# A change to a kernel

A Trainium2 kernel in raw Bass for eight cores. Each change is traced through the code before it is run; then its result is given, and at the end why.

## The inputs

From the reference program:

~~~python
kernel_name = 'mk_recurrent_d2_jaxref_1024_9b3c95'
~~~

The reference program's inputs, by name, type and shape, before any split over the cores:

~~~text
L0_attn_x: float32 [8, 4096, 1024]
L0_attn_Wk: float32 [1024, 1024]
L0_attn_Wv: float32 [1024, 1024]
L0_attn_Wr: float32 [1024, 1024]
L0_attn_Wo: float32 [1024, 1024]
L0_attn_time_decay: float32 [1024]
L0_attn_time_first: float32 [1024]
L0_ffn_w_gate: int32 [3072, 1024]
L0_ffn_w_up: int32 [3072, 1024]
L0_ffn_w_down: int32 [1024, 3072]
L1_attn_guidance_trajectories: float32 [512, 1024]
L1_ffn_weight: float32 [1024, 1024]
~~~

## The kernel

This version passes the check below. Parts that the changes do not touch are left out, as marked.

~~~python
import contextlib
import numpy as np
import ml_dtypes
import concourse.bass as bass
import concourse.mybir as mybir
from concourse.bass_utils import run_bass_kernel_spmd
F32 = mybir.dt.float32
BF16 = mybir.dt.bfloat16
I32 = mybir.dt.int32
AF = mybir.ActivationFunctionType
ALU = mybir.AluOpType
AX = mybir.AxisListType.X
S, D, HID, G = 4096, 1024, 3072, 512
T = 512
NT = T // 128
NCH = S // T
DB = D // 128
HB = HID // 128
GB = G // 128
NU = 28
NR = 4
XO = 8
KVR_BANKS = (6, 7, 0, 1, 2, 3)
def _r(t, pat, **kw):
    return t.rearrange(pat, **kw)
def window_weights():
    W = 8
    def pw(s, k):
        if s - W + k < 0 or s < 1:
            return 0.0
        w = min(s, W)
        j = k - (W - w)
        return 0.1 + 0.9 * j / (w - 1) if w > 1 else 0.1
    mcat = np.zeros((128, 256), np.float64)
    mfirst = np.zeros((128, 128), np.float64)
    for s in range(128):
        for k in range(W):
            j = s - W + 1 + k
            if j >= 0:
                mcat[j, s] = pw(128 + s, k)
                mfirst[j, s] = pw(s, k)
            else:
                mcat[128 + j, 128 + s] = pw(128 + s, k)
    return mcat.astype(np.float32), mfirst.astype(np.float32)
def build_fused():
    nc = bass.Bass("TRN2", target_bir_lowering=False)
    def dram(name, shape, dt, kind="ExternalInput"):
        return nc.dram_tensor(name, shape, dt, kind=kind).ap()
    x_in = dram("x", [S, D], F32)
    w_kvr = dram("w_kvr", [8, 128, 3072], F32)
    w_gu = dram("w_gu", [12, 128, 4096], I32)
    w_o = dram("w_o", [2, 128, 4096], F32)
    w_d = dram("w_d", [6, 128, 4096], I32)
    td_c = dram("td_c", [128, DB], F32)
    tf_c = dram("tf_c", [128, DB], F32)
    guid_d = dram("guid", [G, D], F32)
    wlT_d = dram("wlT", [D, D], F32)
    ident_d = dram("ident", [128, 128], BF16)
    mcat_d = dram("mcat", [128, 256], F32)
    mfirst_d = dram("mfirst", [128, 128], F32)
    ones_d = dram("ones", [128, 128], F32)
    out_d = dram("out", [S, D], F32, "ExternalOutput")
    b_kvr = dram("b_kvr", [8, 128, 3072], BF16, "Internal")
    b_gu = dram("b_gu", [12, 128, 4096], BF16, "Internal")
    b_o = dram("b_o", [2, 128, 4096], BF16, "Internal")
    b_d = dram("b_d", [6, 128, 4096], BF16, "Internal")
    es = contextlib.ExitStack()
    sbt = lambda name, shape, dt: es.enter_context(nc.sbuf_tensor(name, shape, dt))
    ring = [sbt("ring%d" % i, [128, 4096], BF16) for i in range(NR)]
    xbuf = [sbt("xa", [128, NT, D], F32), sbt("xb", [128, NT, D], F32)]
    xn0T = sbt("xn0T", [128, DB, T], BF16)
    kc = [sbt("kc%d" % i, [128, T], BF16) for i in range(2)]
    kvs = sbt("kvs", [128, 8, T], BF16)
    trs = sbt("trs", [128, DB, T], BF16)
    zs = [sbt("zs%d" % i, [128, T], F32) for i in range(2)]
    wkv = [sbt("wkv%d" % i, [128, T], BF16) for i in range(2)]
    h_sb = sbt("h", [128, HB, T], BF16)
    sgt = [sbt("sgt%d" % i, [128, T], BF16) for i in range(2)]
    g0 = [sbt("g0_%d" % i, [128, T], BF16) for i in range(2)]
    t1 = [sbt("t1_%d" % i, [128, T], BF16) for i in range(2)]
    xnt = [sbt("xnt%d" % i, [128, D], BF16) for i in range(2)]
    xn1T = sbt("xn1T", [128, DB, XO + T], BF16)
    eT = sbt("eT", [128, DB, T], BF16)
    dif = sbt("dif", [128, 5, D], BF16)
    exps = [sbt("exp%d" % i, [128, G], BF16) for i in range(2)]
    gwT = sbt("gwT", [128, GB, 128], BF16)
# ... lines 87 to 119 left out
    rsum = sbt("rsum", [128, 2], F32)
    gn2 = sbt("gn2", [128, GB], F32)
    ginv = sbt("ginv", [128, GB], F32)
    aw = sbt("aw", [128, DB], F32)
    awsum = sbt("awsum", [128, 1], F32)
    scaleB = sbt("scaleB", [128, 1], F32)
    rscB = sbt("rscB", [128, 1], F32)
    stmp = sbt("stmp", [128, 1], F32)
    ps = es.enter_context(nc.psum_tensor("ps", [128, 8, 512], F32))
    pt = [es_bank for es_bank in (ps[:, 4, :].bitcast(BF16), ps[:, 5, :].bitcast(BF16))]
    names = ["consts", "xin00", "xin01", "xin02", "xin03", "xin10", "xin11", "xin12", "xin13",
             "cl0", "cl1", "cl2", "cl3", "ld0", "ld1", "ld2", "ld3", "wb0", "wb1", "wb2", "wb3", "st0", "st1", "stg0", "stg1",
             "x0_tp", "x1_tp", "e_tp", "k_mm", "v_mm", "r_mm", "gate_mm", "up_mm", "o_mm", "du_mm", "dn_mm",
             "den_mm", "dots_mm", "gw_mm", "num_mm", "f1_mm", "g_tp", "tot_mm",
             "apre", "k_ev", "th_ev", "x0_ev", "x1_ev", "m2_a", "w_a", "sg_a", "exp_a", "g1_a", "s_ev", "g0_a",
             "gsq_a", "abs_a", "gt_ev",
             "dpre", "bs0_d", "bn0_d", "ap0_d", "t1_d", "x1_d", "bs1_d", "bn1_d", "ap1_d", "col_d", "kv_d",
             "e_d", "dif_ev", "den_d", "mc_d", "rs_d", "mg_d", "gw_ev", "tg_d", "h_d", "scan_d", "wkv_d", "out_d",
             "gnrm_d", "asum_d", "scl_d", "wp_d", "wl_d",
             "ppre", "pstep", "r0_p", "r1_p", "mag_p", "st_p", "x2_p", "ginv_p"]
    q = {n: es.enter_context(nc.semaphore(n)) for n in names}
    xin = [[q["xin%d%d" % (b, j)] for j in range(NT)] for b in range(2)]
    cl = [q["cl%d" % i] for i in range(NR)]
    ld = [q["ld%d" % i] for i in range(NR)]
    wb = [q["wb%d" % i] for i in range(NR)]
    st = [q["st0"], q["st1"]]
    stg = [q["stg0"], q["stg1"]]
    def unit_bf(u):
        if u < 8:
            return b_kvr[u], 3072
        if u < 20:
            return b_gu[u - 8], 4096
        if u in (20, 24):
            return b_o[(u - 20) // 4], 4096
        return b_d[u - 21 if u < 24 else u - 22], 4096
    def unit_in(u):
        if u < 8:
            return w_kvr[u]
        if u < 20:
            return w_gu[u - 8]
        if u in (20, 24):
            return w_o[(u - 20) // 4]
        return w_d[u - 21 if u < 24 else u - 22]
    def wait_landed(e, c, u):
        if c == 0:
            e.wait_ge(cl[u % NR], 16 * (u // NR + 1))
        else:
            e.wait_ge(ld[u % NR], 16 * (7 * (c - 1) + u // NR + 1))
    def wait_consumed(e, n):
        c, u = n // NU, n % NU
        if u < 8:
            e.wait_ge(q["r_mm"], 8 * c + u + 1)
        elif u < 20:
            e.wait_ge(q["up_mm"], 24 * c + 2 * (u - 8) + 2)
        elif u == 20 or u == 24:
            e.wait_ge(q["o_mm"], 8 * c + u - 16)
        elif u == 23 or u == 27:
            e.wait_ge(q["dn_mm"], 8 * c + u - 19)
        else:
            e.wait_ge(q["du_mm"], 4 * c + (u - 20 if u < 24 else u - 22))
    def xtile(c, j):
        return xbuf[c % 2][:, j, :]
    def prep_src(k):
        if k < 4:
            return guid_d[k * 128:(k + 1) * 128, :]
        i = (k - 4) % 8
        return wlT_d[i * 128:(i + 1) * 128, :]
    def sp(e):
        def load_x(c, j):
            r0 = c * T + j * 128
            e.dma_start(out=xtile(c, j), in_=x_in[r0:r0 + 128, :]).then_inc(xin[c % 2][j], 16)
        def store(t):
            e.wait_ge(q["x2_p"], t + 1)
            e.dma_start(out=out_d[t * 128:(t + 1) * 128, :], in_=tg[t % 2][:]).then_inc(st[t % 2], 16)
        for j in range(NT):
            load_x(0, j)
        for dst, src in ((identb[:], ident_d), (tdc[:], td_c), (tfc[:], tf_c), (mcat[:], mcat_d),
                         (mfirst[:], mfirst_d), (onesb[:], ones_d)):
            e.dma_start(out=dst, in_=src).then_inc(q["consts"], 16)
        for j in range(NT):
            load_x(1, j)
        for u in range(NU):
            dst, cols = unit_bf(u)
            wait_landed(e, 0, u)
            e.dma_start(out=dst, in_=ring[u % NR][:, 0:cols]).then_inc(wb[u % NR], 16)
        for c in range(1, NCH):
            for u in range(NU):
                src, cols = unit_bf(u)
                if c == 1 and u < NR:
                    e.wait_ge(wb[u], 16 * 7)
                wait_consumed(e, c * NU + u - NR)
                e.dma_start(out=ring[u % NR][:, 0:cols], in_=src).then_inc(ld[u % NR], 16)
                if u in (15, 18, 21, 24):
                    i = (u - 15) // 3
                    store(4 * (c - 1) + i)
                    if c + 1 < NCH:
                        load_x(c + 1, i)
        for i in range(NT):
            store(4 * (NCH - 1) + i)
        for b in range(2):
            e.wait_ge(st[b], 16 * 16)
    def pool(e):
        steps = [0]
        def fence(ins):
            ins.then_inc(q["pstep"], 1)
            steps[0] += 1
            e.wait_ge(q["pstep"], steps[0])
        def rsqrt(dst, v, n, done):
            y, a = py_[:, 0:n], pa_[:, 0:n]
            fence(e.tensor_tensor(y, v, mhalf[:, 0:n], ALU.pow))
            fence(e.tensor_tensor(a, y, y, ALU.mult))
            fence(e.tensor_tensor(a, a, v, ALU.mult))
            fence(e.tensor_scalar(a, a, -0.5, 1.5, ALU.mult, ALU.add))
            ins = e.tensor_tensor(dst, y, a, ALU.mult)
            if done is None:
                fence(ins)
            else:
                ins.then_inc(q[done], 1)
        def cast(u):
            _, cols = unit_bf(u)
            if u >= NR:
                wait_consumed(e, u - NR)
                e.wait_ge(wb[u % NR], 16 * (u // NR))
            e.dma_start(out=ring[u % NR][:, 0:cols], in_=unit_in(u)).then_inc(cl[u % NR], 16)
        def ln0_rstd(c, j):
            e.wait_ge(q["bn0_d"], 4 * c + j + 1)
            fence(e.tensor_scalar(pv_[:, 0:1], mv0[:, j, 1:2], 1e-5, None, ALU.add))
            rsqrt(rstd0[:, j:j + 1], pv_[:, 0:1], 1, "r0_p")
        def kvr(c):
# ... lines 249 to 254 left out
            if c > 1:
                e.wait_ge(q["den_mm"], c - 1)
                e.wait_ge(q["mg_d"], 4 * (c - 1))
                e.tensor_copy(w5[:, 0:1], w5[:, NT:NT + 1])
            e.wait_ge(q["m2_a"], 4 * c)
# ... lines 260 to 269 left out
        def ug(c):
            for i in range(NT if c > 0 else 0):
                t = 4 * (c - 1) + i
                e.wait_ge(q["tg_d"], t + 1)
                e.tensor_tensor(tg[t % 2][:], tg[t % 2][:], xtile(c - 1, i), ALU.add).then_inc(q["x2_p"], 1)
        e.memset(mhalf[:], -0.5)
# ... lines 276 to 281 left out
        for u in range(NR, NU):
# ... lines 283 to 288 left out
            if u == 23:
                for j in range(NT):
                    ln0_rstd(1, j)
        for c in range(1, NCH + 1):
            kvr(c)
            ug(c)
            if c + 1 < NCH:
                for j in range(NT):
                    ln0_rstd(c + 1, j)
    def pe(e):
        def flip(bank, src, done):
            for b in range(DB):
                m = e.transpose(pt[bank][:, b * 128:(b + 1) * 128], src(b), identb[:])
            m.then_inc(q[done], 1)
        def x0_flip(c, j):
            e.wait_ge(q["ap0_d"], 4 * c + j + 1)
            if j >= 2:
                e.wait_ge(q["x0_ev"], 4 * c + j - 1)
            elif c == 1:
                e.wait_ge(q["scl_d"], 3)
                e.wait_ge(q["gt_ev"], 4)
            elif c > 1:
                e.wait_ge(q["gw_ev"], 4 * (c - 2) + j + 3)
            flip(j % 2, lambda b: xnt[j % 2][:, b * 128:(b + 1) * 128], "x0_tp")
        def x1_flip(c, j):
            e.wait_ge(q["ap1_d"], 4 * c + j + 1)
            if j >= 2:
                e.wait_ge(q["x1_ev"], 4 * c + j - 1)
            elif c + 1 < NCH:
                e.wait_ge(q["x0_ev"], 4 * (c + 1) + j + 3)
            else:
                e.wait_ge(q["gw_ev"], 4 * (c - 1) + j + 3)
            flip(j % 2, lambda b: xnt[j % 2][:, b * 128:(b + 1) * 128], "x1_tp")
        def e_flip(c, j):
            e.wait_ge(q["e_d"], 4 * c + j + 1)
            if j >= 2:
                e.wait_ge(q["dif_ev"], 4 * c + j - 1)
            else:
                e.wait_ge(q["x1_ev"], 4 * c + j + 3)
            flip(j % 2, lambda b: eT[:, b, j * 128:(j + 1) * 128], "e_tp")
        def den(c):
            e.wait_ge(q["w_a"], c + 1)
            e.wait_ge(q["dif_ev"], 4 * c + 4)
            o = ps[:, 5, 0:NT]
            if c == 0:
                e.matmul(o[:, 0:1], mfirst[:], w5[:, 1:2], start=True, stop=True)
                e.matmul(o[:, 1:NT], mcat[:, 0:128], w5[:, 2:NT + 1], start=True, stop=False)
                m = e.matmul(o[:, 1:NT], mcat[:, 128:256], w5[:, 1:NT], start=False, stop=True)
            else:
                e.matmul(o, mcat[:, 0:128], w5[:, 1:NT + 1], start=True, stop=False)
                m = e.matmul(o, mcat[:, 128:256], w5[:, 0:NT], start=False, stop=True)
            m.then_inc(q["den_mm"], 1)
        def dots(c, i):
            if i == 0:
                e.wait_ge(q["dif_ev"], 4 * c + 4)
            elif i == 1:
                e.wait_ge(q["den_d"], 2 * c + 1)
            else:
                e.wait_ge(q["gw_ev"], 4 * c + i - 1)
            for b in range(DB):
                m = e.matmul(ps[:, 4 + i % 2, :], eT[:, b, i * 128:(i + 1) * 128], guid_nT[:, b, :],
                             start=(b == 0), stop=(b == DB - 1))
            m.then_inc(q["dots_mm"], 1)
        def f1(c, i, bank):
            t = 4 * c + i
            if bank == 6:
                if i > 0:
                    e.wait_ge(q["tg_d"], t)
                else:
                    e.wait_ge(q["k_ev"], 8 * (c + 1) + 7)
                    e.wait_ge(q["kv_d"], 8 * (c + 1) + 7)
            elif i >= 2:
                e.wait_ge(q["g1_a"], t - 1)
            if c == 0 and i == 0:
                e.wait_ge(q["wl_d"], 8)
            e.wait_ge(q["x1_ev"], t + 1)
            for b in range(DB):
                for h2 in range(2):
                    m = e.matmul(ps[:, bank + h2, :], xn1T[:, b, XO + i * 128:XO + (i + 1) * 128],
                                 wl_tern[:, b, h2 * 512:(h2 + 1) * 512], start=(b == 0), stop=(b == DB - 1))
            m.then_inc(q["f1_mm"], 1)
        def gws(c, i):
            t = 4 * c + i
            e.wait_ge(q["mg_d"], t + 1)
            for gi in range(GB):
                o = ps[:, 4 + i % 2, gi * 128:(gi + 1) * 128]
                m = e.matmul(o, exps[t % 2][:, gi * 128:(gi + 1) * 128], mg[t % 2][:, 0:128],
                             start=True, stop=(t == 0))
                if t > 0:
                    m = e.matmul(o, exps[1 - t % 2][:, gi * 128:(gi + 1) * 128],
                                 mg[1 - t % 2][:, 128:256], start=False, stop=True)
            m.then_inc(q["gw_mm"], 1)
        def num(c, i, own):
            t = 4 * c + i
            if own:
                if i > 0:
                    e.wait_ge(q["tg_d"], t)
                else:
                    e.wait_ge(q["s_ev"], 8 * (c + 1))
            else:
                e.wait_ge(q["g1_a"], t + 1)
            e.wait_ge(q["mc_d"], t + 1)
            for h2 in range(2):
                e.matmul(ps[:, 6 + h2, :], mc[t % 2][:, 0:128], dif[:, t % 5, h2 * 512:(h2 + 1) * 512],
                         start=True, stop=False)
            if t > 0:
                for h2 in range(2):
                    e.matmul(ps[0:32, 6 + h2, :], mc[1 - t % 2][:, 128:160],
                             dif[:, (t - 1) % 5, h2 * 512:(h2 + 1) * 512], start=False, stop=False)
            e.wait_ge(q["gw_ev"], t + 1)
            for gi in range(GB):
                for h2 in range(2):
                    m = e.matmul(ps[:, 6 + h2, :], gwT[:, gi, :], guidb[:, gi, h2 * 512:(h2 + 1) * 512],
                                 start=False, stop=(gi == GB - 1))
            m.then_inc(q["num_mm"], 1)
        def kvr(c):
            if c == NCH:
                for j in range(NT):
                    x1_flip(c - 1, j)
                f1(c - 1, 0, 0)
                for j in range(NT):
                    e_flip(c - 1, j)
                f1(c - 1, 1, 2)
                return
            e.wait_ge(q["x0_ev"], 4 * c + 4)
            for eb in range(DB):
                wait_landed(e, c, eb)
                wv = ring[eb % NR][:, 0:3072].rearrange("p (k i e) -> p k i e", k=3, i=DB)
                for k, done, evicted in ((0, "k_mm", "k_ev"), (1, "v_mm", "kv_d"), (2, "r_mm", "th_ev")):
                    n = 3 * eb + k
                    if n >= 6:
                        e.wait_ge(q[evicted], 8 * c + eb - 1)
                    elif c > 0 and n < 2:
                        e.wait_ge(q["s_ev"], 8 * c - 1 + n)
                    elif c > 0:
                        e.wait_ge(q["g0_a"], 8 * (c - 1) + 4 + n - 1)
                    for i in range(DB):
                        m = e.matmul(ps[:, KVR_BANKS[n % 6], :], wv[:, k, i, :], xn0T[:, i, :],
                                     start=(i == 0), stop=(i == DB - 1))
                    m.then_inc(q[done], 1)
                if c > 0:
                    if eb < 2:
                        x1_flip(c - 1, 2 * eb)
                        x1_flip(c - 1, 2 * eb + 1)
                    elif eb < 4:
                        e_flip(c - 1, 2 * eb - 4)
                        e_flip(c - 1, 2 * eb - 3)
        def ug(c):
            if c == NCH:
                L = c - 1
                den(L)
                dots(L, 0)
                dots(L, 1)
                gws(L, 0)
                num(L, 0, True)
                f1(L, 2, 0)
                dots(L, 2)
                gws(L, 1)
                num(L, 1, True)
# ... lines 448 to 454 left out
            for hb in range(HB):
# ... lines 456 to 458 left out
                wv = ring[u % NR][:].rearrange("p (b k i e) -> p b k i e", b=2, k=2, i=DB)
                for k, done, evicted in ((0, "gate_mm", "sg_a"), (1, "up_mm", "h_d")):
                    if hb >= 2:
                        e.wait_ge(q[evicted], 24 * c + hb - 1)
                    elif hb == 0 and k == 0:
                        e.wait_ge(q["th_ev"], 8 * c + 7)
                    elif hb == 0:
# ... lines 466 to 499 left out
        def od(c):
            for h2 in range(2):
                u = 20 + 4 * h2
                wait_landed(e, c, u)
                if h2 == 0:
                    e.wait_ge(q["out_d"], 8 * c + 8)
                wv = ring[u % NR][:].rearrange("p (i e) -> p i e", i=DB)
                for j in range(NT):
# ... lines 508 to 510 left out
                    elif c > 0:
                        e.wait_ge(q["tg_d"], 4 * c)
                    else:
                        e.wait_ge(q["kv_d"], 7)
                        e.wait_ge(q["k_ev"], 7)
                    for i in range(DB):
                        m = e.matmul(ps[:, 6 + j % 2, :], trs[:, i, j * 128:(j + 1) * 128], wv[:, i, :],
                                     start=(i == 0), stop=(i == DB - 1))
                    m.then_inc(q["o_mm"], 1)
                if h2 == 0:
                    e.wait_ge(q["h_d"], 24 * c + 24)
                elif c + 1 < NCH:
                    x0_flip(c + 1, 3)
                for v in range(3):
# ... lines 525 to 527 left out
                    for j in range(NT):
                        if v == 0 and h2 == 1:
                            e.wait_ge(q["g0_a"], 8 * c + j + 1)
                        for b in range(8):
                            m = e.matmul(ps[:, j, :], h_sb[:, 8 * v + b, j * 128:(j + 1) * 128], wv[:, b, :],
                                         start=(v == 0 and b == 0), stop=(v == 2 and b == 7))
                        if v == 2:
                            m.then_inc(q["dn_mm"], 1)
                        elif j == NT - 1:
                            m.then_inc(q["du_mm"], 1)
                    if h2 == 0 and c + 1 < NCH:
                        x0_flip(c + 1, v)
        e.wait_ge(q["consts"], 96)
        for j in range(NT):
            x0_flip(0, j)
        for c in range(NCH + 1):
            kvr(c)
            ug(c)
            if c < NCH:
                od(c)
    def dve(e):
        def ln0_stats(c, j):
            e.wait_ge(xin[c % 2][j], 16 * (c // 2 + 1))
            e.bn_stats(bst0[:, j, 0:6], xtile(c, j)[:, 0:512])
            e.bn_stats(bst0[:, j, 6:12], xtile(c, j)[:, 512:1024]).then_inc(q["bs0_d"], 1)
            e.wait_ge(q["bs0_d"], 4 * c + j + 1)
            e.bn_aggr(mv0[:, j, :], bst0[:, j, :]).then_inc(q["bn0_d"], 1)
        def ln0_apply(c, j):
            if j >= 2:
                e.wait_ge(q["x0_tp"], 4 * c + j - 1)
            elif c == 1:
                e.wait_ge(q["g_tp"], 4)
            elif c > 1:
                e.wait_ge(q["x1_tp"], 4 * (c - 2) + j + 3)
            e.wait_ge(q["r0_p"], 4 * c + j + 1)
            e.tensor_scalar(xnt[j % 2][:], xtile(c, j), mv0[:, j, 0:1], rstd0[:, j:j + 1],
                            ALU.subtract, ALU.mult).then_inc(q["ap0_d"], 1)
        def residual(c, h2, j):
            n = 8 * c + 4 * h2 + j
            half = slice(h2 * 512, (h2 + 1) * 512)
            e.wait_ge(q["g0_a"], n + 1)
            e.wait_ge(q["s_ev"], n + 1)
            e.tensor_tensor(t1[j % 2][:], kvs[:, 4 * h2 + j, :], g0[j % 2][:], ALU.mult).then_inc(q["t1_d"], 1)
            e.wait_ge(q["t1_d"], n + 1)
            e.tensor_tensor(xtile(c, j)[:, half], xtile(c, j)[:, half], t1[j % 2][:], ALU.add
                            ).then_inc(q["x1_d"], 1)
            e.wait_ge(q["x1_d"], n + 1)
            e.bn_stats(bst1[:, j, 6 * h2:6 * h2 + 6], xtile(c, j)[:, half]).then_inc(q["bs1_d"], 1)
            if h2 == 1:
                e.wait_ge(q["bs1_d"], n + 1)
                e.bn_aggr(mv1[:, j, :], bst1[:, j, :]).then_inc(q["bn1_d"], 1)
        def ln1_apply(c, j):
            if j >= 2:
                e.wait_ge(q["x1_tp"], 4 * c + j - 1)
            elif c + 1 < NCH:
                e.wait_ge(q["x0_tp"], 4 * (c + 1) + j + 3)
            e.wait_ge(q["r1_p"], 4 * c + j + 1)
            e.tensor_scalar(xnt[j % 2][:], xtile(c, j), mv1[:, j, 0:1], rstd1[:, j:j + 1],
                            ALU.subtract, ALU.mult).then_inc(q["ap1_d"], 1)
        def diffs(c, j):
            e.wait_ge(q["x1_ev"], 4 * c + j + 1)
            a = XO + j * 128
            e.tensor_tensor(eT[:, :, j * 128:(j + 1) * 128], xn1T[:, :, a:a + 128], xn1T[:, :, a - 1:a + 127],
                            ALU.subtract).then_inc(q["e_d"], 1)
        def dif_evict(c, j):
            t = 4 * c + j
            e.wait_ge(q["e_tp"], t + 1)
            e.tensor_copy(dif[:, t % 5, :], pt[j % 2]).then_inc(q["dif_ev"], 1)
        def kv(c, eb):
            e.wait_ge(q["k_ev"], 8 * c + eb + 1)
            e.wait_ge(q["v_mm"], 8 * c + eb + 1)
            e.tensor_tensor(kvs[:, eb, :], ps[:, KVR_BANKS[(3 * eb + 1) % 6], :], kc[eb % 2][:], ALU.mult
                            ).then_inc(q["kv_d"], 1)
        def recur(c, eb):
            n = 8 * c + eb
            z = zs[eb % 2]
            e.wait_ge(q["kv_d"], n + 1)
            e.tensor_tensor_scan(z[:], dec[:, eb:eb + 1].broadcast_to([128, T]), kvs[:, eb, :],
                                 zcarry[:, eb:eb + 1], ALU.mult, ALU.add).then_inc(q["scan_d"], 1)
            e.wait_ge(q["scan_d"], n + 1)
            e.scalar_tensor_tensor(wkv[eb % 2][:, 0:1], kvs[:, eb, 0:1], eu[:, eb:eb + 1], zcarry[:, eb:eb + 1],
                                   ALU.mult, ALU.add)
            e.scalar_tensor_tensor(wkv[eb % 2][:, 1:T], kvs[:, eb, 1:T], eu[:, eb:eb + 1], z[:, 0:T - 1],
                                   ALU.mult, ALU.add).then_inc(q["wkv_d"], 1)
            e.wait_ge(q["wkv_d"], n + 1)
            e.tensor_copy(zcarry[:, eb:eb + 1], z[:, T - 1:T])
            e.wait_ge(q["th_ev"], n + 1)
            e.scalar_tensor_tensor(trs[:, eb, :], trs[:, eb, :], 1.0, wkv[eb % 2][:], ALU.add, ALU.mult
                                   ).then_inc(q["out_d"], 1)
        def window_matrix(c, i):
            t = 4 * c + i
            e.wait_ge(q["st_p"], c + 1)
            if t >= 2:
                e.wait_ge(q["num_mm"], t)
            if t == 0:
                e.tensor_scalar(mc[0][:, 128:160], mcat[:, 128:160], c1s[:, 0:1], None, ALU.mult)
                e.tensor_scalar(mc[0][:, 0:128], mfirst[:], c1s[:, 0:1], None, ALU.mult).then_inc(q["mc_d"], 1)
            else:
                e.tensor_scalar(mc[t % 2][:], mcat[:, 0:160], c1s[:, i:i + 1], None, ALU.mult).then_inc(q["mc_d"], 1)
        def softmax_matrix(c, i):
            t = 4 * c + i
            e.wait_ge(q["exp_a"], t + 1)
            e.reciprocal(rsum[:, t % 2:t % 2 + 1], sume[:, t % 2:t % 2 + 1]).then_inc(q["rs_d"], 1)
            e.wait_ge(q["rs_d"], t + 1)
            if t >= 2:
                e.wait_ge(q["gw_mm"], t)
            r, c2 = rsum[:, t % 2:t % 2 + 1], c2s[:, i:i + 1]
            if t == 0:
                e.tensor_scalar(mg[0][:, 128:256], mcat[:, 128:256], r, c2, ALU.mult, ALU.mult)
                e.tensor_scalar(mg[0][:, 0:128], mfirst[:], r, c2, ALU.mult, ALU.mult).then_inc(q["mg_d"], 1)
            else:
                e.tensor_scalar(mg[t % 2][:], mcat[:], r, c2, ALU.mult, ALU.mult).then_inc(q["mg_d"], 1)
        def gw_evict(c, i):
            t = 4 * c + i
            e.wait_ge(q["gw_mm"], t + 1)
            if t > 0:
                e.wait_ge(q["num_mm"], t)
            e.tensor_copy(gwT[:], ps[:, 4 + i % 2, :].rearrange("p (g t) -> p g t", g=GB)).then_inc(q["gw_ev"], 1)
        def window_sum(c):
            e.wait_ge(q["den_mm"], c + 1)
            e.tensor_scalar_max(rden[:], ps[:, 5, 0:NT], 1e-8).then_inc(q["den_d"], 1)
            e.wait_ge(q["den_d"], 2 * c + 1)
            e.reciprocal(rden[:], rden[:]).then_inc(q["den_d"], 1)
        def trajectory(c, i):
            t = 4 * c + i
            e.wait_ge(q["num_mm"], t + 1)
            e.wait_ge(q["g1_a"], t + 1)
            e.wait_ge(q["den_d"], 2 * c + 2)
            if t >= 2:
                e.wait_ge(st[t % 2], 16 * (t // 2))
            e.scalar_tensor_tensor(tg[t % 2][:], _r(ps[:, 6:8, :], "p a b -> p (a b)"), rden[:, i:i + 1], g1[:],
                                   ALU.mult, ALU.mult).then_inc(q["tg_d"], 1)
        def kvr(c):
            if c > 0:
                L = c - 1
                if L > 0:
                    e.tensor_copy(xn1T[:, :, XO - 1:XO], xn1T[:, :, XO + T - 1:XO + T]).then_inc(q["col_d"], 1)
                for j in range(3):
                    residual(L, 1, j)
                ln1_apply(L, 0)
                residual(L, 1, 3)
                ln1_apply(L, 1)
            if c == NCH:
                ln1_apply(L, 2)
                ln1_apply(L, 3)
                for j in range(NT):
                    diffs(L, j)
                for j in range(NT):
                    dif_evict(L, j)
                return
            if c == 0:
                for eb in range(DB):
                    kv(c, eb)
                return
            kv(c, 0)
            ln1_apply(L, 2)
            ln1_apply(L, 3)
            diffs(L, 0)
            diffs(L, 1)
            kv(c, 1)
            diffs(L, 2)
            diffs(L, 3)
            kv(c, 2)
            dif_evict(L, 0)
            dif_evict(L, 1)
            kv(c, 3)
            dif_evict(L, 2)
            dif_evict(L, 3)
            for eb in range(4, DB):
                kv(c, eb)
        def ug(c):
            L = c - 1
            if c == NCH:
                window_matrix(L, 0)
                window_sum(L)
                for i in range(NT):
                    softmax_matrix(L, i)
                    gw_evict(L, i)
                    if i + 1 < NT:
                        window_matrix(L, i + 1)
                    trajectory(L, i)
                return
            for hb in range(HB):
                n = 24 * c + hb
                e.wait_ge(q["sg_a"], n + 1)
                e.wait_ge(q["up_mm"], n + 1)
                e.tensor_tensor(h_sb[:, hb, :], ps[:, (2 * hb + 1) % 4, :], sgt[hb % 2][:], ALU.mult
                                ).then_inc(q["h_d"], 1)
                if hb % 2 == 0 and hb < 16:
                    recur(c, hb // 2)
                if c > 0:
                    i, at = hb // 6, hb % 6
                    if hb == 0:
                        window_sum(L)
                    if at == 0:
                        window_matrix(L, i)
                    elif at == 1:
                        softmax_matrix(L, i)
                    elif at == 3:
                        gw_evict(L, i)
                    elif at == 4:
                        trajectory(L, i)
                else:
                    prep(hb)
        def prep(hb):
            if 1 <= hb < 5:
# ... lines 734 to 739 left out
                else:
                    e.wait_ge(q["x0_tp"], gi + 3)
                e.tensor_scalar(xnt[gi % 2][:], tg[gi % 2][:], ginv[:, gi:gi + 1], None, ALU.mult
                                ).then_inc(q["gnrm_d"], 1)
# ... lines 744 to 754 left out
            elif 14 <= hb < 22:
# ... lines 756 to 759 left out
                e.tensor_scalar(wl_tern[:, i, :], w, rscB[:, 0:1], 0.5, ALU.mult, ALU.is_gt)
                e.tensor_scalar(dif[:, i % 2, :], w, rscB[:, 0:1], -0.5, ALU.mult, ALU.is_lt).then_inc(q["wp_d"], 1)
                e.wait_ge(q["wp_d"], i + 1)
                e.tensor_tensor(wl_tern[:, i, :], wl_tern[:, i, :], dif[:, i % 2, :], ALU.subtract).then_inc(q["wl_d"], 1)
        def od(c):
            if c + 1 < NCH:
# ... lines 766 to 773 left out
            residual(c, 0, 1)
            if c + 1 < NCH:
                ln0_apply(c + 1, 3)
            residual(c, 0, 2)
# ... lines 778 to 786 left out
        e.wait_ge(q["consts"], 96)
        for c in range(NCH + 1):
            kvr(c)
            ug(c)
            if c < NCH:
                od(c)
    def act(e):
        def x0_evict(c, j):
            e.wait_ge(q["x0_tp"], 4 * c + j + 1)
            e.copy(xn0T[:, :, j * 128:(j + 1) * 128], _r(pt[j % 2], "p (i t) -> p i t", i=DB)
                   ).then_inc(q["x0_ev"], 1)
        def x1_evict(c, j):
            e.wait_ge(q["x1_tp"], 4 * c + j + 1)
            if j == 3 and c > 0:
                e.wait_ge(q["col_d"], c)
            a = XO + j * 128
            e.copy(xn1T[:, :, a:a + 128], _r(pt[j % 2], "p (i t) -> p i t", i=DB)).then_inc(q["x1_ev"], 1)
        def square(c, j):
            t = 4 * c + j
            e.wait_ge(q["dif_ev"], t + 1)
            if j == 0 and c > 0:
                e.wait_ge(q["st_p"], c)
                e.wait_ge(q["tg_d"], 4 * c)
            if t > 0:
                e.wait_ge(q["m2_a"], t)
            e.activation(g1[:], dif[:, t % 5, :], AF.Square, accum_out=m2[:, j:j + 1]).then_inc(q["m2_a"], 1)
        def weights(c):
            e.wait_ge(q["mag_p"], c + 1)
            e.activation(w5[:, 1:NT + 1], mag[:], AF.Tanh, scale=2.0).then_inc(q["w_a"], 1)
        def softmax_exp(c, i):
            t = 4 * c + i
            e.wait_ge(q["dots_mm"], t + 1)
            e.wait_ge(q["st_p"], c + 1)
            if t >= 2:
                e.wait_ge(q["gw_mm"], t)
                e.wait_ge(q["rs_d"], t - 1)
            e.activation(exps[t % 2][:], ps[:, 4 + i % 2, :], AF.Exp, scale=esc[:, i:i + 1],
                         accum_out=sume[:, t % 2:t % 2 + 1]).then_inc(q["exp_a"], 1)
        def gate1(c, i, bank):
            t = 4 * c + i
            e.wait_ge(q["f1_mm"], t + 1)
            if i > 0:
                e.wait_ge(q["tg_d"], t)
            else:
                e.wait_ge(q["m2_a"], 4 * c + 4)
            e.activation(g1[:], _r(ps[:, bank:bank + 2, :], "p a b -> p (a b)"), AF.Silu, scale=scaleB[:, 0:1]
                         ).then_inc(q["g1_a"], 1)
        def down_gate(c, h2, j):
            n = 8 * c + 4 * h2 + j
            e.wait_ge(q["dn_mm"], n + 1)
            if n >= 2:
                e.wait_ge(q["t1_d"], n - 1)
            e.activation(g0[j % 2][:], ps[:, j, :], AF.Silu, scale=1.0 / 16129.0).then_inc(q["g0_a"], 1)
        def attn_evict(c, h2, j):
            n = 8 * c + 4 * h2 + j
            e.wait_ge(q["o_mm"], n + 1)
            e.activation(kvs[:, 4 * h2 + j, :], ps[:, 6 + j % 2, :], AF.Copy, scale=0.5).then_inc(q["s_ev"], 1)
        def kvr(c):
            L = c - 1
            if c == NCH:
                for j in range(NT):
                    x1_evict(L, j)
                for j in range(NT):
                    square(L, j)
                weights(L)
                return
            for eb in range(DB):
                n = 8 * c + eb
                e.wait_ge(q["k_mm"], n + 1)
                if n >= 2:
                    e.wait_ge(q["kv_d"], n - 1)
                e.copy(kc[eb % 2][:], ps[:, KVR_BANKS[3 * eb % 6], :]).then_inc(q["k_ev"], 1)
                e.wait_ge(q["r_mm"], n + 1)
                if eb == 0 and c > 0:
                    e.wait_ge(q["o_mm"], 8 * c)
                e.activation(trs[:, eb, :], ps[:, KVR_BANKS[(3 * eb + 2) % 6], :], AF.Tanh, scale=0.5
                             ).then_inc(q["th_ev"], 1)
                if c > 0:
                    if eb < 2:
                        x1_evict(L, 2 * eb)
                        x1_evict(L, 2 * eb + 1)
                    elif 3 <= eb < 5:
                        square(L, 2 * eb - 6)
                        square(L, 2 * eb - 5)
                    elif eb == 6:
                        weights(L)
        def ug(c):
            L = c - 1
            if c == NCH:
                gate1(L, 0, 0)
                softmax_exp(L, 0)
                softmax_exp(L, 1)
                gate1(L, 1, 2)
                softmax_exp(L, 2)
                gate1(L, 2, 0)
                softmax_exp(L, 3)
                gate1(L, 3, 2)
                return
            for hb in range(HB):
                n = 24 * c + hb
                if c > 0:
                    if hb % 6 == 1:
                        softmax_exp(L, hb // 6)
                    elif hb % 6 == 2:
                        gate1(L, hb // 6, 6)
                else:
                    prep(hb)
                e.wait_ge(q["gate_mm"], n + 1)
                if n >= 2:
                    e.wait_ge(q["h_d"], n - 1)
                e.activation(sgt[hb % 2][:], ps[:, 2 * hb % 4, :], AF.Silu, scale=1.0 / 127.0
                             ).then_inc(q["sg_a"], 1)
# ... lines 899 to 965 left out
    def blocks(w, dt):
        w = np.asarray(w, dt)
        o, i = w.shape
        return w.reshape(o // 128, 128, i // 128, 128).transpose(0, 3, 2, 1)
    def halves(w, dt):
        w = np.asarray(w, dt)
        o, i = w.shape
        return w.reshape(2, o // 2, i // 128, 128).transpose(0, 3, 2, 1)
# ... lines 974 to 990 left out
_NC_CACHE = {}
def kernel(**inputs):
    x = np.asarray(inputs["L0_attn_x"], np.float32)
    B = x.shape[0]
# ... lines 995 to 1006 left out
~~~

## The check

Each version is built for the chip and then run in the instruction-level simulator with its race detector on. The run must end, and the outputs must be finite and agree with the reference within bounds. A version can fail by a data race, a semaphore race, a deadlock, NaN or inf, wrong values, a read of memory that it has not written, or a refusal by the build. The simulator fills memory that was never written with NaN and refuses most reads of bytes that still belong to an earlier tile.

## Change 1, to the kernel above

~~~diff
--- before.py
+++ after.py
@@ -64,6 +64,7 @@
     b_gu = dram("b_gu", [12, 128, 4096], BF16, "Internal")
     b_o = dram("b_o", [2, 128, 4096], BF16, "Internal")
     b_d = dram("b_d", [6, 128, 4096], BF16, "Internal")
+    row_d = dram("row", [1, D], BF16, "Internal")
     es = contextlib.ExitStack()
     sbt = lambda name, shape, dt: es.enter_context(nc.sbuf_tensor(name, shape, dt))
     ring = [sbt("ring%d" % i, [128, 4096], BF16) for i in range(NR)]
@@ -129,12 +130,12 @@
     pt = [es_bank for es_bank in (ps[:, 4, :].bitcast(BF16), ps[:, 5, :].bitcast(BF16))]
     names = ["consts", "xin00", "xin01", "xin02", "xin03", "xin10", "xin11", "xin12", "xin13",
              "cl0", "cl1", "cl2", "cl3", "ld0", "ld1", "ld2", "ld3", "wb0", "wb1", "wb2", "wb3", "st0", "st1", "stg0", "stg1",
-             "x0_tp", "x1_tp", "e_tp", "k_mm", "v_mm", "r_mm", "gate_mm", "up_mm", "o_mm", "du_mm", "dn_mm",
+             "x0_tp", "x1_tp", "sh0", "sh1", "cr0", "cr1", "row", "k_mm", "v_mm", "r_mm", "gate_mm", "up_mm", "o_mm", "du_mm", "dn_mm",
              "den_mm", "dots_mm", "gw_mm", "num_mm", "f1_mm", "g_tp", "tot_mm",
              "apre", "k_ev", "th_ev", "x0_ev", "x1_ev", "m2_a", "w_a", "sg_a", "exp_a", "g1_a", "s_ev", "g0_a",
              "gsq_a", "abs_a", "gt_ev",
              "dpre", "bs0_d", "bn0_d", "ap0_d", "t1_d", "x1_d", "bs1_d", "bn1_d", "ap1_d", "col_d", "kv_d",
-             "e_d", "dif_ev", "den_d", "mc_d", "rs_d", "mg_d", "gw_ev", "tg_d", "h_d", "scan_d", "wkv_d", "out_d",
+             "row0_d", "e_d", "dif_d", "den_d", "mc_d", "rs_d", "mg_d", "gw_ev", "tg_d", "h_d", "scan_d", "wkv_d", "out_d",
              "gnrm_d", "asum_d", "scl_d", "wp_d", "wl_d",
              "ppre", "pstep", "r0_p", "r1_p", "mag_p", "st_p", "x2_p", "ginv_p"]
     q = {n: es.enter_context(nc.semaphore(n)) for n in names}
@@ -143,6 +144,8 @@
     ld = [q["ld%d" % i] for i in range(NR)]
     wb = [q["wb%d" % i] for i in range(NR)]
     st = [q["st0"], q["st1"]]
+    sh = [q["sh0"], q["sh1"]]
+    cr = [q["cr0"], q["cr1"]]
     stg = [q["stg0"], q["stg1"]]
     def unit_bf(u):
         if u < 8:
@@ -188,6 +191,23 @@
         def load_x(c, j):
             r0 = c * T + j * 128
             e.dma_start(out=xtile(c, j), in_=x_in[r0:r0 + 128, :]).then_inc(xin[c % 2][j], 16)
+        def shift(c, j):
+            t = 4 * c + j
+            if t >= 5:
+                e.wait_ge(q["num_mm"], t - 3)
+            if j == 0 and c > 0:
+                e.wait_ge(cr[1], 16 * 2 * c)
+                e.dma_start(out=dif[0:1, t % 5, :], in_=row_d).then_inc(q["row"], 16)
+            e.wait_ge(q["ap1_d"], t + 1)
+            e.dma_start(out=dif[1:128, t % 5, :], in_=xnt[j % 2][0:127, :]).then_inc(sh[j % 2], 16)
+            if j < 3:
+                if t >= 4:
+                    e.wait_ge(q["num_mm"], t - 2)
+                e.dma_start(out=dif[0:1, (t + 1) % 5, :], in_=xnt[j % 2][127:128, :]).then_inc(cr[j % 2], 16)
+            else:
+                if c > 0:
+                    e.wait_ge(q["row"], 16 * c)
+                e.dma_start(out=row_d, in_=xnt[j % 2][127:128, :]).then_inc(cr[j % 2], 16)
         def store(t):
             e.wait_ge(q["x2_p"], t + 1)
             e.dma_start(out=out_d[t * 128:(t + 1) * 128, :], in_=tg[t % 2][:]).then_inc(st[t % 2], 16)
@@ -209,11 +229,16 @@
                     e.wait_ge(wb[u], 16 * 7)
                 wait_consumed(e, c * NU + u - NR)
                 e.dma_start(out=ring[u % NR][:, 0:cols], in_=src).then_inc(ld[u % NR], 16)
+                if u in (3, 4):
+                    shift(c - 1, 2 * u - 6)
+                    shift(c - 1, 2 * u - 5)
                 if u in (15, 18, 21, 24):
                     i = (u - 15) // 3
                     store(4 * (c - 1) + i)
                     if c + 1 < NCH:
                         load_x(c + 1, i)
+        for j in range(NT):
+            shift(NCH - 1, j)
         for i in range(NT):
             store(4 * (NCH - 1) + i)
         for b in range(2):
@@ -319,16 +344,9 @@
             else:
                 e.wait_ge(q["gw_ev"], 4 * (c - 1) + j + 3)
             flip(j % 2, lambda b: xnt[j % 2][:, b * 128:(b + 1) * 128], "x1_tp")
-        def e_flip(c, j):
-            e.wait_ge(q["e_d"], 4 * c + j + 1)
-            if j >= 2:
-                e.wait_ge(q["dif_ev"], 4 * c + j - 1)
-            else:
-                e.wait_ge(q["x1_ev"], 4 * c + j + 3)
-            flip(j % 2, lambda b: eT[:, b, j * 128:(j + 1) * 128], "e_tp")
         def den(c):
             e.wait_ge(q["w_a"], c + 1)
-            e.wait_ge(q["dif_ev"], 4 * c + 4)
+            e.wait_ge(q["x1_ev"], 4 * c + 4)
             o = ps[:, 5, 0:NT]
             if c == 0:
                 e.matmul(o[:, 0:1], mfirst[:], w5[:, 1:2], start=True, stop=True)
@@ -340,7 +358,8 @@
             m.then_inc(q["den_mm"], 1)
         def dots(c, i):
             if i == 0:
-                e.wait_ge(q["dif_ev"], 4 * c + 4)
+                e.wait_ge(q["x1_ev"], 4 * c + 4)
+                e.wait_ge(q["e_d"], 4 * c + 4)
             elif i == 1:
                 e.wait_ge(q["den_d"], 2 * c + 1)
             else:
@@ -406,8 +425,6 @@
                 for j in range(NT):
                     x1_flip(c - 1, j)
                 f1(c - 1, 0, 0)
-                for j in range(NT):
-                    e_flip(c - 1, j)
                 f1(c - 1, 1, 2)
                 return
             e.wait_ge(q["x0_ev"], 4 * c + 4)
@@ -427,12 +444,11 @@
                                      start=(i == 0), stop=(i == DB - 1))
                     m.then_inc(q[done], 1)
                 if c > 0:
-                    if eb < 2:
-                        x1_flip(c - 1, 2 * eb)
-                        x1_flip(c - 1, 2 * eb + 1)
-                    elif eb < 4:
-                        e_flip(c - 1, 2 * eb - 4)
-                        e_flip(c - 1, 2 * eb - 3)
+                    if eb == 0:
+                        x1_flip(c - 1, 0)
+                        x1_flip(c - 1, 1)
+                    elif eb < 3:
+                        x1_flip(c - 1, eb + 1)
         def ug(c):
             if c == NCH:
                 L = c - 1
@@ -559,6 +575,7 @@
                 e.wait_ge(q["g_tp"], 4)
             elif c > 1:
                 e.wait_ge(q["x1_tp"], 4 * (c - 2) + j + 3)
+                e.wait_ge(cr[j], 16 * 2 * (c - 1))
             e.wait_ge(q["r0_p"], 4 * c + j + 1)
             e.tensor_scalar(xnt[j % 2][:], xtile(c, j), mv0[:, j, 0:1], rstd0[:, j:j + 1],
                             ALU.subtract, ALU.mult).then_inc(q["ap0_d"], 1)
@@ -579,6 +596,8 @@
         def ln1_apply(c, j):
             if j >= 2:
                 e.wait_ge(q["x1_tp"], 4 * c + j - 1)
+                e.wait_ge(q["dif_d"], 4 * c + j - 1)
+                e.wait_ge(cr[j % 2], 16 * (2 * c + 1))
             elif c + 1 < NCH:
                 e.wait_ge(q["x0_tp"], 4 * (c + 1) + j + 3)
             e.wait_ge(q["r1_p"], 4 * c + j + 1)
@@ -589,10 +608,16 @@
             a = XO + j * 128
             e.tensor_tensor(eT[:, :, j * 128:(j + 1) * 128], xn1T[:, :, a:a + 128], xn1T[:, :, a - 1:a + 127],
                             ALU.subtract).then_inc(q["e_d"], 1)
-        def dif_evict(c, j):
+        def token_diffs(c, j):
             t = 4 * c + j
-            e.wait_ge(q["e_tp"], t + 1)
-            e.tensor_copy(dif[:, t % 5, :], pt[j % 2]).then_inc(q["dif_ev"], 1)
+            e.wait_ge(sh[j % 2], 16 * (2 * c + j // 2 + 1))
+            if j > 0:
+                e.wait_ge(cr[(j - 1) % 2], 16 * (2 * c + (j - 1) // 2 + 1))
+            elif c > 0:
+                e.wait_ge(q["row"], 16 * c)
+            else:
+                e.wait_ge(q["row0_d"], 1)
+            e.tensor_tensor(dif[:, t % 5, :], xnt[j % 2][:], dif[:, t % 5, :], ALU.subtract).then_inc(q["dif_d"], 1)
         def kv(c, eb):
             e.wait_ge(q["k_ev"], 8 * c + eb + 1)
             e.wait_ge(q["v_mm"], 8 * c + eb + 1)
@@ -662,37 +687,41 @@
                 L = c - 1
                 if L > 0:
                     e.tensor_copy(xn1T[:, :, XO - 1:XO], xn1T[:, :, XO + T - 1:XO + T]).then_inc(q["col_d"], 1)
+                else:
+                    e.memset(dif[0:1, 0, :], 0.0).then_inc(q["row0_d"], 1)
                 for j in range(3):
                     residual(L, 1, j)
                 ln1_apply(L, 0)
                 residual(L, 1, 3)
                 ln1_apply(L, 1)
             if c == NCH:
+                token_diffs(L, 0)
                 ln1_apply(L, 2)
+                token_diffs(L, 1)
                 ln1_apply(L, 3)
+                token_diffs(L, 2)
+                token_diffs(L, 3)
                 for j in range(NT):
                     diffs(L, j)
-                for j in range(NT):
-                    dif_evict(L, j)
                 return
             if c == 0:
                 for eb in range(DB):
                     kv(c, eb)
                 return
             kv(c, 0)
+            token_diffs(L, 0)
             ln1_apply(L, 2)
+            token_diffs(L, 1)
             ln1_apply(L, 3)
+            kv(c, 1)
             diffs(L, 0)
             diffs(L, 1)
-            kv(c, 1)
+            kv(c, 2)
+            token_diffs(L, 2)
+            token_diffs(L, 3)
             diffs(L, 2)
+            kv(c, 3)
             diffs(L, 3)
-            kv(c, 2)
-            dif_evict(L, 0)
-            dif_evict(L, 1)
-            kv(c, 3)
-            dif_evict(L, 2)
-            dif_evict(L, 3)
             for eb in range(4, DB):
                 kv(c, eb)
         def ug(c):
@@ -803,7 +832,7 @@
             e.copy(xn1T[:, :, a:a + 128], _r(pt[j % 2], "p (i t) -> p i t", i=DB)).then_inc(q["x1_ev"], 1)
         def square(c, j):
             t = 4 * c + j
-            e.wait_ge(q["dif_ev"], t + 1)
+            e.wait_ge(q["dif_d"], t + 1)
             if j == 0 and c > 0:
                 e.wait_ge(q["st_p"], c)
                 e.wait_ge(q["tg_d"], 4 * c)
@@ -862,9 +891,11 @@
                 e.activation(trs[:, eb, :], ps[:, KVR_BANKS[(3 * eb + 2) % 6], :], AF.Tanh, scale=0.5
                              ).then_inc(q["th_ev"], 1)
                 if c > 0:
-                    if eb < 2:
-                        x1_evict(L, 2 * eb)
-                        x1_evict(L, 2 * eb + 1)
+                    if eb == 0:
+                        x1_evict(L, 0)
+                        x1_evict(L, 1)
+                    elif eb < 3:
+                        x1_evict(L, eb + 1)
                     elif 3 <= eb < 5:
                         square(L, 2 * eb - 6)
                         square(L, 2 * eb - 5)
~~~

### Trace

1. The diff, hunk by hunk.
 - New DRAM `row_d` [1, D] BF16.
 - Semaphores: `e_tp` and `dif_ev` go; `sh0`, `sh1`, `cr0`, `cr1`, `row`, `row0_d`, `dif_d` come; lists `sh` and `cr` are added.
 - SP: `shift(c, j)` moves `xnt` rows 0..126 to `dif` rows 1..127, and row 127 to row 0 of the next slot, or to `row_d` when j = 3. It is called at u = 3, 4 of chunk c+1, and after the loop for chunk 7.
 - PE: `e_flip` is removed; `den` and `dots` wait on `x1_ev` (and `e_d`); `x1_flip` is spread over eb 0, 1, 2.
 - DVE: `ln0_apply` waits `cr[j]`; `ln1_apply` with j >= 2 waits `dif_d` and `cr`; `token_diffs` replaces `dif_evict`; a memset of `dif[0:1, 0, :]`; `kvr` is reordered.
 - ACT: `square` waits `dif_d`; `x1_evict` is spread over eb 0, 1, 2.

2. Operands. `xnt`, `dif` and `row_d` are all BF16, so the SP DMAs cast nothing. `dif[1:128]` and `xnt[0:127]` both have 127 partitions. `tensor_tensor(dif, xnt, dif, subtract)` starts every operand at partition 0 and overlaps its output exactly. The semaphore list grows by five and stays below the 256 on the core, of which some are reserved. All legal.

3. Values. Row p of `dif[t%5]` becomes xn(p) - xn(p-1). Row 0 comes from row 127 of the preceding tile: by the cross DMA for j = 1..3, by `row_d` for j = 0 with c > 0, and by the memset for t = 0. `token_diffs` waits `sh` for rows 1..127, and `cr`, `row` or `row0_d` for row 0. All 128 rows are written before the first read, and the difference is that of `diffs`.

4. Counts. `sh0` counts (c,0) and (c,2): targets 16(2c+1) and 16(2c+2). For c = 3, j = 2 the target is 128, the eighth DMA. `cr0` counts (c,0) and (c,2); `cr1` counts (c,1) and (c,3). `row` counts one per c >= 1.
 Can two DMAs in flight share one semaphore? (c,2) needs `ap1_d` from `ln1_apply(c, 2)`, which waits `cr0` at 16(2c+1), and `token_diffs(c, 0)` before it waited `sh0`. (c,3) follows the `cr1` wait in `ln1_apply(c, 3)` and `sh1` in `token_diffs(c, 1)`. (c+1,0) follows `token_diffs(c, 3)`, which waited `cr0` at 16(2c+2). (c+1,1) follows SP's own wait on `cr1` at 16*2(c+1). No semaphore is shared in flight.

5. Reuse of `dif` slots. Slot t%5 last held t-5, read by num(t-5) and num(t-4); `num_mm >= t - 3` covers both. The cross write to (t+1)%5 replaces t-4, read by num(t-4) and num(t-3); `num_mm >= t - 2` covers both. Trips: t = 5 waits 2, t = 16 waits 13, t = 31 waits 28. At t = 4 slot 4 is fresh. Slots 0 and 1 were scratch in `prep` on DVE, earlier in that queue than the `ap1_d` that SP awaits. `square` precedes `num` through `m2_a`, `st_p` and `mc_d`; the Pool lines between are partly left out and not altered. `row_d` is rewritten only after `row >= 16 * c`. Closed.

6. Does `kvr(c)` deadlock? Take c = 1. SP loads units 0..3, then does `shift(0, 0)` and `shift(0, 1)`, needing `ap1_d` 1 and 2, which DVE produces before `kv(1, 0)`. Unit 4 needs `r_mm >= 9`, from eb = 0. `ln1_apply(0, 2)` needs `x1_tp >= 1`, flipped after eb = 0, plus `dif_d` 1 and `cr0` 16. PE flips j = 2 after eb = 1 and j = 3 after eb = 2; both need only `ap1_d` and earlier evictions. Unit 5 comes after `shift(0, 3)`, which needs `ap1_d` 4, met before `kv(1, 1)`. ACT meets `square` at eb = 3, after `x1_evict(0, 3)`; DVE's `kv(1, 3)` needs ACT's eb = 3 copy, which precedes `square`. `diffs(0, 3)` needs `x1_ev` 4 from ACT eb = 2. No cycle. In the tail, `token_diffs(7, 0)` needs only shifts on `ap1_d` 29, already issued.

7. PSUM. Banks 4 and 5 were last held by `e_flip`; now by `x1_flip`. `den` writes bank 5 after `x1_ev >= 4 * c + 4`, and `dots` writes bank 4 after the same. `f1(7, 1, 2)` writes banks 2 and 3 after the flips, whose `ap1_d` follows `residual(7, 1, 3)` and its `g0_a` wait. Closed.

8. Reuse of `xnt`, which now has DMA readers. Each tile of x1 is read by PE, by the `sh` DMA, by the `cr` DMA (row 127) and by `token_diffs`.
 - `ln1_apply(c, 2)` and `(c, 3)`: `cr` is waited, `sh` is waited inside `token_diffs`. Closed.
 - `ln0_apply(c, 0)` and `(c, 1)`, c > 1: the old tiles are (c-2, 2) and (c-2, 3); `e.wait_ge(cr[j], 16 * 2 * (c - 1))` is the full count of chunk c-2. Closed. The index stays 0 or 1, since j >= 2 takes the first branch.
 - `ln1_apply(c, 0)` and `(c, 1)`, c < 7: the tile replaced is x0 of chunk c+1, covered by `x0_tp`.
 - `ln1_apply(7, 0)` and `(7, 1)`: is anything waited? `elif c + 1 < NCH` is false, so only `r1_p` remains. No x0 of chunk 8 lies between, so the tiles replaced are x1 of (6,2) and (6,3).

9. `ln1_apply(7, 0)` replaces (6,2): `token_diffs(6, 3)` waited `cr[0]` at 16*14. Ordered.
 `ln1_apply(7, 1)` replaces (6,3), whose row 127 is read by `e.dma_start(out=row_d, in_=xnt[j % 2][127:128, :]).then_inc(cr[j % 2], 16)`, raising `cr1` to 16*14 = 224. Who waits for 224? `ln0_apply(7, 1)` waited 16*2*6 = 192, which is chunk 5. `ln1_apply(7, 3)` waits 240, but comes later. SP waits 224 in `shift(7, 0)`, and DVE learns of it only through `sh0` and `row` in `token_diffs(7, 0)`, placed after `ln1_apply(7, 1)`.

10. An indirect path? `r1_p` comes from `bn1_d`, from residuals of chunk 7, fed by PE and by ring loads that SP issued after the row DMA. Those loads raise `ld`, not `cr1`. The Trainium skill (DMA page) says completion is not FIFO per issuing engine and names the completion semaphore as the ordering an author has. It also says a later descriptor's completion on one SDMA engine's queue implies earlier reads there are finished; a checker counting that could see an order. By semaphores alone there is none. The sibling DMA `sh1` of (6,3) is waited by `token_diffs(6, 3)`, so only row 127 of `xnt[1]` is exposed.

11. Weighing. Values, counts, slots, PSUM and progress close. One pair stays open on every schedule: the DMA read of `xnt[1][127:128]` for (6,3) and DVE's write in `ln1_apply(7, 1)`. In time they are almost a chunk apart, so the values would likely be right, but a detector that goes by semaphores should report the pair. The forecast is a data race; a pass is possible if queue order or elapsed time counts.

Verdict before the run: it fails with a data race (chance of passing: 27 in 100).

### Result

The version failed with a semaphore race.

~~~text
SemaphoreRace: The program ends on core 0 but no engine of the core is ordered after these semaphore increments. Wait for each on core 0 before the program ends (a plain Pool drain also waits for Pool's own DMAs):
  semaphore $130 cr1: SP (I-756) (incremented it to 256)
~~~

## Trying a fix

The message says that SP's increment of `cr1` to 256 has no engine ordered after it at the program's end. `cr[1]` gets one 16 from `shift(c, 1)` and one from `shift(c, 3)`, so over eight chunks 256 is the sixteenth DMA: the `row_d` write of `shift(7, 3)`, added by the change. The highest waits on `cr1` are for 240, in `ln1_apply(7, 3)` and `token_diffs(7, 2)`; SP's wait in `shift(7, 0)` is for 224. The final waits cover only `st`. A repair can wait for 256 or not issue that DMA. Its row would serve a chunk 8 that does not exist, so the `else` arm is limited to `c + 1 < NCH`. The other new counts end waited: `sh0` and `sh1` at 256, `cr0` at 256 in `token_diffs(7, 3)`, `row` at 112.

~~~diff
--- before.py
+++ after.py
@@ -205,5 +205,5 @@
                     e.wait_ge(q["num_mm"], t - 2)
                 e.dma_start(out=dif[0:1, (t + 1) % 5, :], in_=xnt[j % 2][127:128, :]).then_inc(cr[j % 2], 16)
-            else:
+            elif c + 1 < NCH:
                 if c > 0:
                     e.wait_ge(q["row"], 16 * c)
~~~

`cr1` now ends at 240, which DVE waits for, and no printed wait asks for 256, so no deadlock comes in. `row_d` still carries chunks 0 to 6. The pair of step 9 remains without a direct wait, but later ring loads that DVE is ordered after, through PE and ACT, put the row read behind it. The run reached its end check without a data race; a value fault could still hide there. Chance of passing: 90 in 100.

The patched version passed the check.

The run confirms that without the last `row_d` DMA the check passes; the patched version was not run on a chip. The patch cures the fault: that row had no reader, and the carried rows of chunks 0 to 6 stay. It adds no wait. SP could instead have waited for `cr[1]` at 256 beside its closing waits on `st`, which would have kept a useless write.

## Why change 1 failed

The rule comes from the message: a DMA's semaphore increment, like this one, must have some engine of the core ordered after it before the program ends. Before the change this transfer did not exist. The differences went through `eT`, the transposes of `e_flip` and the copies of `dif_evict`, whose semaphores had waiting consumers in the last chunk too, and SP's closing waits covered its output stores.

Harm on a chip is unclear. The outputs do not depend on the dropped row, and nothing rewrites its source. The Trainium skill's DMA page wants a DMA semaphore at 0 at its first use.

The trace in hindsight. Step 4 went wrong by omission. It checked targets and sharing, noting "`cr1` counts (c,1) and (c,3)", but never set the final total against the largest wait. Step 9 wrote that "`ln1_apply(7, 3)` waits 240" and did not ask who waits for the next increment. Step 11's claim that the counts close was therefore false, and its forecast of a data race named the wrong fault.

Steps 10 and 11 blamed the row read of `shift(6, 3)` against `ln1_apply(7, 1)`. That pair is unchanged in the patched version, which passed with the race detector on. The order that step 10 set aside is there: within one ring a later packet's write comes after an earlier packet's read. SP's later ring loads of 128 partitions use all 16 engines, PE waits for their full `ld` counts, and `dn_mm` and `g0_a` carry that to DVE's `residual(7, 1, j)` before the write. So "stays open on every schedule" was false, though the run does not print how the detector ordered the pair.

To carry over. When a change adds increments of a semaphore, compare its final total with the largest value any engine waits for, especially where the last trip's consumer belongs to a chunk that does not exist. If the total is larger and the remaining increments are by DMAs, check that some engine is ordered after them in another way; otherwise wait for them, or drop them where nothing uses their work.
